# A change to a kernel

A Trainium2 kernel in Tile. Each change is traced through the code before it is run; then its result is given, and at the end why.

## The inputs

The reference program's inputs, by name, type and shape:

~~~text
x: float32 [4, 512, 256]
ctx_1024: float32 [4, 512, 256]
L0_attn_norm_w: float32 [2, 256]
L0_attn_in_proj_w: float32 [2, 1024, 256]
L0_attn_conv_w: float32 [2, 512, 4]
L0_attn_conv_b: float32 [2, 512]
L0_attn_x_proj_w: float32 [2, 48, 512]
L0_attn_dt_w: float32 [2, 512, 16]
L0_attn_dt_b: float32 [2, 512]
L0_attn_A_log: float32 [2, 512, 16]
L0_attn_Dp: float32 [2, 512]
L0_attn_out_w: float32 [2, 256, 512]
L0_xattn_Wq: float32 [256, 256]
L0_xattn_bq: float32 [256]
L0_xattn_Wk: float32 [256, 256]
L0_xattn_bk: float32 [256]
L0_xattn_Wv: float32 [256, 256]
L0_xattn_bv: float32 [256]
L0_xattn_Wo: float32 [256, 256]
L0_xattn_bo: float32 [256]
L0_ffn_Wg: float32 [256, 8]
L0_ffn_Wu: float32 [8, 256, 512]
L0_ffn_Wd: float32 [8, 512, 256]
L0_ffn_W1: float32 [256, 512]
L0_ffn_W2: float32 [512, 256]
~~~

## The kernel

This version passes the check below. Parts that the changes do not touch are left out, as marked.

~~~python
from contextlib import ExitStack
import numpy as np
import concourse.bass as bass
import concourse.tile as tile
from concourse import mybir
from concourse._compat import with_exitstack
from concourse.masks import make_identity
F32 = mybir.dt.float32
I32 = mybir.dt.int32
AF = mybir.ActivationFunctionType
ALU = mybir.AluOpType
AX = mybir.AxisListType
PSUM = bass.MemoryType.PSUM
P = 128
B, L, D = 4, 512, 256
KD = D // P
TB = L // P
NL = 2
EI = 512
NE = EI // P
NS = 16
RK = 16
DBC = RK + 2 * NS
KC = 4
PAD = KC - 1
BETA = 0.6
EPS = 1e-5
NH, HD = 16, 16
HS = 32
NG = NH * HS // P
QSCALE = 1.0 / float(np.sqrt(HD))
NX = 8
FF = 512
NF = FF // P
NTB = B * TB
TOP = 2
ROWS = B * L
NB = B * L * TOP // P + NX - 1
SPARE = NX
C_CW, C_CB, C_DTB, C_DP = 0, KC, KC + 1, KC + 2
NPC = KC + 3
NQ = 4
QP = P // NQ
SQ = NS // NQ
def blocks(ap):
    return ap.rearrange("(c p) f -> p c f", p=P)
@with_exitstack
# ... lines 48 to 73 left out
):
    nc = tc.nc
    const = ctx.enter_context(tc.tile_pool(name="const", bufs=1))
    small = ctx.enter_context(tc.tile_pool(name="small", bufs=4))
    xs = const.tile([P, B, TB, D], F32, name="xs")
    ident = const.tile([P, P], F32, name="ident")
    make_identity(nc, ident)
    neghalf = const.tile([P, TB], F32, name="neghalf")
    nc.vector.memset(neghalf, -0.5)
    def inv_sqrt(var):
        ve = small.tile([P, TB], F32, name="ve")
        nc.vector.tensor_scalar_add(ve, var, EPS)
        rstd = small.tile([P, TB], F32, name="rstd")
        nc.gpsimd.tensor_tensor(rstd, ve, neghalf, ALU.pow)
        return rstd
    def layernorm(dst, src):
        mv = small.tile([P, TB, 2], F32, name="mv")
        for t in range(TB):
            st = small.tile([P, nc.vector.BN_STATS_DIM], F32, name="st")
            nc.vector.bn_stats(st, src[:, t, :])
            nc.vector.bn_aggr(mv[:, t, :], st)
        rstd = inv_sqrt(mv[:, :, 1])
        for t in range(TB):
            nc.vector.tensor_scalar(
                dst[:, t, :], src[:, t, :], mv[:, t, 0:1], rstd[:, t : t + 1], ALU.subtract, ALU.mult
            )
    def transposed(psum, dst, src, evacuate):
        for k in range(KD):
            pt = psum.tile([P, L], F32, tag="mm", name="pt")
            for t in range(TB):
                nc.tensor.transpose(pt[:, t * P : (t + 1) * P], src[:, t, k * P : (k + 1) * P], ident)
            evacuate(dst[:, k, :], pt, k)
    def by_halves(dst, pt, k):
        if k % 2 == 0:
            nc.scalar.copy(dst, pt)
        else:
            nc.vector.tensor_copy(dst, pt)
    kept = ctx.enter_context(tc.tile_pool(name="kept", bufs=1, space=bass.MemoryType.DRAM))
    kept_k = [kept.tile([D, L], F32, name=f"kept_k{b}") for b in range(B)]
    kept_q = [kept.tile([D, L], F32, name=f"kept_q{b}") for b in range(B)]
    kept_v = [kept.tile([L, D], F32, name=f"kept_v{b}") for b in range(B)]
    rows_in = kept.tile([NX * ROWS + SPARE * P, D], F32, name="rows_in")
    def queries(b, bank, new, wqs, bqs):
        xn = new([P, TB, D], "xn")
        mv = small.tile([P, TB, 2], F32, name="mv")
        for t in range(TB):
            st = small.tile([P, nc.vector.BN_STATS_DIM], F32, name="st")
            nc.vector.bn_stats(st, xs[:, b, t, :])
            nc.vector.bn_aggr(mv[:, t, :], st)
            yield False
        low = small.tile([P, TB], F32, name="low")
        nc.vector.tensor_scalar_mul(low, mv[:, :, 0], -1.0)
        rstd = inv_sqrt(mv[:, :, 1])
        nc.gpsimd.tensor_tensor(low, low, rstd, ALU.mult)
        yield True
        for t in range(TB):
            nc.scalar.activation(
                xn[:, t, :], xs[:, b, t, :], AF.Identity, bias=low[:, t : t + 1], scale=rstd[:, t : t + 1]
            )
        yield True
        xnT = new([P, KD, L], "xnT")
        for k in range(KD):
            pt = bank("pt")
            for t in range(TB):
                nc.tensor.transpose(pt[:, t * P : (t + 1) * P], xn[:, t, k * P : (k + 1) * P], ident)
            yield True
            nc.scalar.copy(xnT[:, k, :], pt)
            yield False
        qs = new([P, KD, L], "qs")
        for m in range(KD):
            pq = bank("pq")
            for k in range(KD):
                nc.tensor.matmul(
                    pq, wqs[:, k, m * P : (m + 1) * P], xnT[:, k, :], start=(k == 0), stop=(k == KD - 1)
                )
            yield True
            nc.scalar.activation(qs[:, m, :], pq, AF.Identity, bias=bqs[:, m : m + 1], scale=QSCALE)
            yield False
        nc.sync.dma_start(blocks(kept_q[b]), qs)
        yield False
    with ExitStack() as ph:
        hold = ph.enter_context(tc.tile_pool(name="ssm_hold", bufs=1))
        wp = ph.enter_context(tc.tile_pool(name="ssm_w", bufs=1))
        wp2 = ph.enter_context(tc.tile_pool(name="ssm_w2", bufs=2))
        dram = ph.enter_context(tc.tile_pool(name="ssm_dram", bufs=2, space=bass.MemoryType.DRAM))
        pre1 = ph.enter_context(tc.tile_pool(name="ssm_pre1", bufs=1))
        pre2 = ph.enter_context(tc.tile_pool(name="ssm_pre2", bufs=2))
        pre3 = ph.enter_context(tc.tile_pool(name="ssm_pre3", bufs=3))
        pre4 = ph.enter_context(tc.tile_pool(name="ssm_pre4", bufs=4))
        ring2 = ph.enter_context(tc.tile_pool(name="ssm_ring2", bufs=2))
        ring3 = ph.enter_context(tc.tile_pool(name="ssm_ring3", bufs=3))
        ps_beta = ph.enter_context(tc.tile_pool(name="ssm_ps_beta", bufs=1, space=PSUM))
        ps_v = ph.enter_context(tc.tile_pool(name="ssm_ps_v", bufs=1, space=PSUM))
        ps_y = ph.enter_context(tc.tile_pool(name="ssm_ps_y", bufs=2, space=PSUM))
        ps = ph.enter_context(tc.tile_pool(name="ssm_ps", bufs=2, space=PSUM))
        ph.enter_context(tc.manual_schedule())
        joined = hold.tile([P, QP], F32, name="joined")
        for q in range(NQ):
            rows = slice(q * QP, (q + 1) * QP)
            nc.vector.tensor_copy(joined[rows], ident[rows, rows])
        beta = ps_beta.tile([P, 2, L], F32, name="beta")
        nc.vector.memset(beta, BETA)
        nc.vector.memset(beta[:, :, 0:1], 0.0)
        decays = [hold.tile([P, 2, L], F32, name=f"decay{i}") for i in range(4)]
        for dA in decays:
            nc.vector.memset(dA[:, :, 0:1], 0.0)
        xpads = [hold.tile([P, PAD + L], F32, name=f"xpad{i}") for i in range(2)]
        for t in xpads:
            nc.vector.memset(t[:, 0:PAD], 0.0)
        nothing = hold.tile([P, 2 * D], F32, name="nothing")
        nc.gpsimd.memset(nothing, 0.0)
        def emptied(r, step=8 * P):
            nc.sync.dma_start(
                rows_in[r : r + step, :].rearrange("(p j c) d -> p j (c d)", p=P, c=2),
                nothing.unsqueeze(1).to_broadcast([P, step // P // 2, 2 * D]),
            )
            return r + step
        def keys_values():
            wkv = ring2.tile([P, KD, 2 * D], F32, tag="h", name="wkv")
            nc.sync.dma_start(wkv[:, :, :D], blocks(wkT))
            nc.sync.dma_start(wkv[:, :, D:], blocks(wvT))
            bvs = ring2.tile([P, 2, L], F32, tag="h", name="bvs")
            nc.sync.dma_start(bvs[:, 0, :D], bv.partition_broadcast(P))
            bks = small.tile([P, KD], F32, name="bks")
            nc.sync.dma_start(bks, bk)
            for b in range(B):
                cT = ring3.tile([P, KD, L], F32, tag="m", name="cT")
                nc.sync.dma_start(cT, blocks(ctxT[b]))
                ks = ring3.tile([P, KD, L], F32, tag="hc", name="ks")
                for m in range(KD):
                    pk = ps_y.tile([P, L], F32, tag="y", name="pk")
                    for k in range(KD):
                        nc.tensor.matmul(
                            pk, wkv[:, k, m * P : (m + 1) * P], cT[:, k, :], start=(k == 0), stop=(k == KD - 1)
                        )
                    yield
                    nc.vector.tensor_scalar(ks[:, m, :], pk, bks[:, m : m + 1], None, ALU.add)
                nc.sync.dma_start(blocks(kept_k[b]), ks)
                vs = ring3.tile([P, TB, D], F32, tag="hc", name="vs")
                for t in range(0, TB, 2):
                    pv = ps_y.tile([P, 2, D], F32, tag="y", name="pv")
                    for i in range(2):
                        for k in range(KD):
                            nc.tensor.matmul(
                                pv[:, i, :],
                                cT[:, k, (t + i) * P : (t + i + 1) * P],
                                wkv[:, k, D:],
                                start=(k == 0),
                                stop=(k == KD - 1),
                            )
                    yield
                    nc.vector.tensor_tensor(
                        vs[:, t : t + 2, :], pv, bvs[:, :1, :D].to_broadcast([P, 2, D]), ALU.add
                    )
                nc.sync.dma_start(blocks(kept_v[b]), vs)
        weights = {}
        def load_weights(l):
            nw = wp.tile([P, KD], F32, name="nw")
            nc.sync.dma_start(nw, norm_w[l].rearrange("(k p) -> p k", p=P), allow_slow_non_contiguous=True)
            inw = [None, None]
            inw[0] = wp.tile([P, KD, EI], F32, name="inw0")
            nc.sync.dma_start(inw[0], blocks(in_wT[l])[:, :, :EI])
            chn = wp.tile([P, NE, NPC], F32, name="chn")
            nc.sync.dma_start(chn, blocks(chan[l]))
            xpw = wp.tile([P, NE, DBC], F32, name="xpw")
            nc.sync.dma_start(xpw, blocks(xp_wT[l]))
            dtw = wp.tile([RK, EI], F32, name="dtw")
            nc.sync.dma_start(dtw, dt_wT[l])
            outw = wp2.tile([P, NE, D], F32, name="outw")
            nc.sync.dma_start(outw, blocks(out_wT[l]))
            negA = wp2.tile([P, NE, NQ, SQ], F32, name="negA")
            nc.sync.dma_start(negA, a_log[l])
            nc.scalar.activation(negA, negA, AF.Exp)
            nc.vector.tensor_scalar_mul(negA, negA, -1.0)
            taps = wp.tile([P, NE, KC, P], F32, name="taps")
            diagD = wp2.tile([P, NE, P], F32, name="diagD")
            for e in range(NE):
                for k in range(KC):
                    nc.scalar.activation(taps[:, e, k, :], ident, AF.Copy, scale=chn[:, e, C_CW + k : C_CW + k + 1])
                nc.scalar.activation(diagD[:, e, :], ident, AF.Copy, scale=chn[:, e, C_DP : C_DP + 1])
            weights[l] = nw, inw, chn, xpw, dtw, outw, negA, taps, diagD
        made = {}
        stored = set()
        def bank(name):
            return ps.tile([P, L], F32, tag="mm", name=name)
        def inner(l, half, xnT, m):
            pp = bank("pp")
            for k in range(KD):
                nc.tensor.matmul(
                    pp,
                    weights[l][1][half][:, k, m * P : (m + 1) * P],
                    xnT[:, k, :],
                    start=(k == 0),
                    stop=(k == KD - 1),
                )
            return pp
        def prologue(l, b):
            if b == 0:
                load_weights(l)
            nw, inw, chn, xpw, dtw, outw, negA, taps, diagD = weights[l]
            cur = xs[:, b]
            if l == 0:
                xt = pre1.tile([P, TB, D], F32, tag="xn", name="xt")
                nc.sync.dma_start(xt, blocks(x[b]))
                mv = small.tile([P, TB, 2], F32, name="mv")
                for t in range(TB):
                    st = small.tile([P, nc.vector.BN_STATS_DIM], F32, name="st")
                    nc.vector.bn_stats(st, xt[:, t, :])
                    nc.vector.bn_aggr(mv[:, t, :], st)
                low = small.tile([P, TB], F32, name="low")
                nc.vector.tensor_scalar_mul(low, mv[:, :, 0], -1.0)
                rstd = inv_sqrt(mv[:, :, 1])
                nc.gpsimd.tensor_tensor(low, low, rstd, ALU.mult)
                yield
                for t in range(TB):
                    nc.scalar.activation(
                        cur[:, t, :], xt[:, t, :], AF.Identity, bias=low[:, t : t + 1], scale=rstd[:, t : t + 1]
                    )
            else:
                yield
            yield
            ssq = small.tile([P, TB], F32, name="ssq")
            xn = pre1.tile([P, TB, D], F32, tag="xn", name="xn")
            for t in range(TB):
                nc.scalar.activation(xn[:, t, :], cur[:, t, :], AF.Square, accum_out=ssq[:, t : t + 1])
            yield
            nc.vector.tensor_scalar_mul(ssq, ssq, 1.0 / D)
            rstd = inv_sqrt(ssq)
            yield
            for t in range(TB):
                nc.scalar.activation(xn[:, t, :], cur[:, t, :], AF.Copy, scale=rstd[:, t : t + 1])
            yield
            yield
            xnT = pre1.tile([P, KD, L], F32, name="xnT")
            pts = []
            for k in range(KD):
                pts.append(bank("pt"))
                for t in range(TB):
                    nc.tensor.transpose(pts[k][:, t * P : (t + 1) * P], xn[:, t, k * P : (k + 1) * P], ident)
            yield
            for k in range(KD):
                nc.scalar.activation(xnT[:, k, :], pts[k], AF.Copy, scale=nw[:, k : k + 1])
            xb = [pre3.tile([P, 2, L], F32, name="xb") for _ in range(2)]
            for i in range(2):
                pps = []
                for j in range(2):
                    pps.append(inner(l, 0, xnT, 2 * i + j))
                    yield
                    nc.scalar.copy(xpads[j][:, PAD:], pps[j])
                pcs = []
                for j in range(2):
                    pcs.append(bank("pc"))
                    for k in range(KC):
                        nc.tensor.matmul(
                            pcs[j],
                            taps[:, 2 * i + j, k, :],
                            xpads[j][:, k : k + L],
                            start=(k == 0),
                            stop=(k == KC - 1),
                        )
                    yield
                    e = 2 * i + j
                    nc.scalar.activation(xb[i][:, j, :], pcs[j], AF.Silu, bias=chn[:, e, C_CB : C_CB + 1])
            pd = bank("pd")
            for e in range(NE):
                nc.tensor.matmul(
                    pd[:DBC, :], xpw[:, e, :], xb[e // 2][:, e % 2, :], start=(e == 0), stop=(e == NE - 1)
                )
            yield
            dbc = pre2.tile([DBC, L], F32, name="dbc")
            nc.scalar.copy(dbc, pd[:DBC, :])
            rows = dram.tile([DBC, L], F32, name="rows")
            nc.sync.dma_start(rows, dbc)
            bc = []
            for name, first in (("Bs", RK), ("Cs", RK + NS)):
                t = pre2.tile([P, SQ, L], F32, name=name)
                for q in range(NQ):
                    r = first + q * SQ
                    nc.sync.dma_start(
                        t[q * QP : (q + 1) * QP], rows[r : r + SQ, :].partition_broadcast(QP)
                    )
                bc.append(t)
            wide = dram.tile([2, EI, L], F32, name="wide")
            made[l, b] = [None, xb, wide, bc, xnT]
            pas = {}
            def steps_of(i):
                for j in range(2):
                    e = 2 * i + j
                    pas[e] = bank("pa")
                    nc.tensor.matmul(pas[e], dtw[:, e * P : (e + 1) * P], dbc[:RK, :], start=True, stop=True)
            steps_of(0)
            yield
            for i in range(2):
                big = pre1.tile([P, 2, L], F32, name="big")
                u = pre1.tile([P, 2, L], F32, name="u")
# ... lines 369 to 376 left out
                w = pre1.tile([P, 2, L], F32, name="w")
                nc.scalar.activation(w, u, AF.Identity, bias=1.0)
                ln = pre1.tile([P, 2, L], F32, name="ln")
# ... lines 380 to 399 left out
        def gates(s):
            l, b = s
            z = [pre3.tile([P, 2, L], F32, name="z") for _ in range(2)]
            made[s][0] = z
            if b == 0:
                weights[l][1][1] = wp.tile([P, KD, EI], F32, name="inw1")
                nc.sync.dma_start(weights[l][1][1], blocks(in_wT[l])[:, :, EI:])
            for e in range(NE):
                pz = inner(l, 1, made[s][4], e)
                yield
                nc.scalar.activation(z[e // 2][:, e % 2, :], pz, AF.Silu)
        steps = [(l, b) for l in range(NL) for b in range(B)]
        pairs = [(s, e, q) for s in steps for e in range(NE) for q in (0, 2)]
        units = [(i, n) for i in range(len(pairs)) for n in range(SQ)]
        copies = {}
        def copied(i):
            s, e, q = pairs[i]
            wide = made[s][2]
            copies[i] = []
            for k, name in enumerate(("deltas", "dxs")):
                t = ring2.tile([P, 2, L], F32, name=name)
                src = wide[k, e * P + q * QP : e * P + (q + 2) * QP, :].rearrange("(a p) t -> p a t", a=2)
                for r in range(NQ):
                    nc.sync.dma_start(t[r * QP : (r + 1) * QP], src)
                copies[i].append(t)
        entering = {}
        def decayed(u):
            i, n = units[u]
            s, e, q = pairs[i]
            dA = decays[u % len(decays)]
            for j in range(2):
                nc.scalar.activation(
                    dA[:, j, 1:], copies[i][0][:, j, 1:], AF.Exp, scale=weights[s[0]][6][:, e, q + j, n : n + 1]
                )
        def driven(u):
            i, n = units[u]
            Bs = made[pairs[i][0]][3][0]
            m = ring3.tile([P, 2, L], F32, name="m")
            nc.gpsimd.tensor_tensor(m, copies[i][1], Bs[:, n, :].unsqueeze(1).to_broadcast([P, 2, L]), ALU.mult)
            entering[u] = m
        ys = {}
        projections = []
        def scanned(u):
            v = ps_v.tile([P, 2, L], F32, name="v")
# ... lines 444 to 451 left out
            h = ring2.tile([P, 2, L], F32, name="h")
# ... lines 453 to 461 left out
        def weighted(u, h):
            i, n = units[u]
            Cs = made[pairs[i][0]][3][1]
            hc = ring3.tile([P, 2, L], F32, name="hc")
            nc.gpsimd.tensor_tensor(hc, h, Cs[:, n, :].unsqueeze(1).to_broadcast([P, 2, L]), ALU.mult)
            return hc
        def summed(u, hc):
            i, n = units[u]
            s, e, q = pairs[i]
            if (s, e) not in ys:
                ys[s, e] = ps_y.tile([P, L], F32, name="y")
# ... lines 473 to 476 left out
            for j in range(2):
                nc.tensor.matmul(
                    ys[s, e][(q + j) * QP : (q + j + 1) * QP, :],
                    joined,
                    hc[:, j, :],
                    start=False,
                    stop=(n == SQ - 1),
                )
        def finished(s, e):
            l, b = s
            z = made[s][0]
            gated = z[e // 2][:, e % 2, :]
            nc.vector.tensor_tensor(gated, ys.pop((s, e)), gated, ALU.mult)
            if e < NE - 1:
                return
            made.pop(s)
            projections.append(projected(s, z))
        def projected(s, z):
            l, b = s
            outw = weights[l][5]
            if l == NL - 1:
                xt = pre1.tile([P, TB, D], F32, tag="xn", name="xt")
                nc.sync.dma_start(xt, blocks(x[b]))
            for t in range(0, TB, 2):
                po = ps.tile([P, 2, D], F32, tag="mm", name="po")
                for i in range(2):
                    for k in range(NE):
                        nc.tensor.matmul(
                            po[:, i, :],
                            z[k // 2][:, k % 2, (t + i) * P : (t + i + 1) * P],
                            outw[:, k, :],
                            start=(k == 0),
                            stop=(k == NE - 1),
                        )
                yield
                cur = xs[:, b, t : t + 2, :]
                nc.vector.tensor_tensor(cur, cur, po, ALU.add)
                if l == NL - 1:
                    nc.gpsimd.tensor_tensor(cur, cur, xt[:, t : t + 2, :], ALU.add)
            yield
        meanwhile = keys_values()
        for _ in prologue(*steps[0]):
            next(meanwhile, None)
        for _ in meanwhile:
            pass
        AHEAD = 2
        LEAD = 3
        copied(0)
        copied(1)
        background = iter(())
        for u in range(LEAD):
            decayed(u)
        for u in range(AHEAD):
            driven(u)
        before = None
        empty = 0
        def queried():
            wqs = wp.tile([P, KD, EI], F32, name="inw0")
            nc.sync.dma_start(wqs[:, :, :D], blocks(wqT))
            bqs = wp.tile([P, KD], F32, name="nw")
            nc.sync.dma_start(bqs, bq)
            nc.scalar.mul(bqs, bqs, QSCALE)
            where = {"xn": "big", "xnT": "u", "qs": "w"}
            for b in range(B - 1):
                for later in queries(
                    b, bank, lambda shape, name: pre1.tile(shape, F32, tag=where[name], name=name), wqs, bqs
                ):
                    if later:
                        yield
        for u, (i, n) in enumerate(units):
            s, e, q = pairs[i]
            if u % 13 == 12 and empty < NX * ROWS + SPARE * P:
                empty = emptied(empty)
            if n == 0 and (e, q) == (0, 0):
                for _ in background:
                    pass
                k = steps.index(s)
                foreground = gates(s)
                background = prologue(*steps[k + 1]) if k + 1 < len(steps) else queried()
                slot = 0
            if u + LEAD < len(units):
                i2, n2 = units[u + LEAD]
                if n2 == 0 and i2 + 1 < len(pairs):
                    while pairs[i2 + 1] not in stored:
                        next(background)
                    copied(i2 + 1)
                decayed(u + LEAD)
            if u + AHEAD < len(units):
                driven(u + AHEAD)
            h = scanned(u)
            if n == 1 and q == 0 and u > SQ:
                finished(*pairs[i - 1][:2])
            if projections:
                if next(projections[0], s) is s:
                    projections.pop()
            elif slot > 1 and foreground is not None:
                if next(foreground, s) is s:
                    foreground = None
            if slot > 0 and (slot <= 6 or foreground is None):
                next(background, None)
            slot += 1
            hc = weighted(u, h)
            if before is not None:
                summed(*before)
            before = u, hc
        for _ in background:
            pass
        summed(*before)
        finished(*pairs[-1][:2])
        for _ in projections.pop():
            pass
    route = ctx.enter_context(tc.tile_pool(name="route", bufs=1))
    route2 = ctx.enter_context(tc.tile_pool(name="route2", bufs=2))
    dram = ctx.enter_context(tc.tile_pool(name="tables", bufs=1, space=bass.MemoryType.DRAM))
    wgs = route.tile([P, KD, NX], F32, name="wgs")
    nc.sync.dma_start(wgs, blocks(wg))
    ties_to = route.tile([P, NX, NX], F32, name="ties_to")
    nc.gpsimd.memset(ties_to, 1.0)
    nc.gpsimd.affine_select(
        out=ties_to,
        in_=ties_to,
# ... lines 598 to 603 left out
    every = route.tile([P, P], F32, name="every")
    nc.gpsimd.memset(every, 1.0)
    lower = route.tile([P, P], F32, name="lower")
    nc.gpsimd.affine_select(
        out=lower,
        in_=every,
# ... lines 610 to 615 left out
    region = route.tile([P, NX], F32, name="region")
    nc.gpsimd.iota(region, pattern=[[ROWS, NX]], base=1, channel_multiplier=0, allow_small_or_imprecise_dtypes=True)
    chain = route.tile([P, NX, TB], F32, name="chain")
    nc.gpsimd.memset(chain, 1.0)
    nc.gpsimd.memset(chain[:, :, 0:1], 0.0)
    xnTs = [route.tile([P, KD, L], F32, name=f"xnT{b}") for b in range(B)]
    sel = route.tile([P, B, TB, NX], F32, name="sel")
    rank = route.tile([P, B, TB, NX], F32, name="rank")
    place = route.tile([P, B, TB, NX], F32, name="place")
    portion = route.tile([P, B, TB, 2], F32, name="portion")
    counts = [route.tile([P, NX], F32, name=f"counts{b}") for b in range(B + 1)]
    nc.vector.memset(counts[0], 0.0)
    unit_row = route.tile([P, 1], F32, name="unit_row")
    nc.vector.tensor_reduce(
        unit_row, ident.rearrange("p (j r) -> p j r", r=HS)[:, :, HD : HD + 1].rearrange("p j o -> p o j"), AX.X, ALU.add
    )
    def chained(*steps):
        for s in steps:
            yield from s
    def routed(b, bank):
        one = [P, TB, NX]
        two = [P, TB, NX, NX]
        xn = route2.tile([P, TB, D], F32, name="xn")
        mv = small.tile([P, TB, 2], F32, name="mv")
        for t in range(TB):
            st = small.tile([P, nc.vector.BN_STATS_DIM], F32, name="st")
            nc.vector.bn_stats(st, xs[:, b, t, :])
            nc.vector.bn_aggr(mv[:, t, :], st)
            yield False
        rstd = inv_sqrt(mv[:, :, 1])
        yield False
        for t in range(TB):
            nc.vector.tensor_scalar(
                xn[:, t, :], xs[:, b, t, :], mv[:, t, 0:1], rstd[:, t : t + 1], ALU.subtract, ALU.mult
            )
            if t % 2 == 1:
                yield False
        for k in range(KD):
            pt = bank("pt")
            for t in range(TB):
                nc.tensor.transpose(pt[:, t * P : (t + 1) * P], xn[:, t, k * P : (k + 1) * P], ident)
            yield True
            by_halves(xnTs[b][:, k, :], pt, k)
            yield False
        pg = bank("pg")
        for t in range(TB):
            for k in range(KD):
# ... lines 663 to 668 left out
                )
        yield True
        logits = pg[:, : TB * NX].rearrange("p (t e) -> p t e", e=NX)
        stat = small.tile([P, TB], F32, name="stat")
        prob = small.tile(one, F32, name="prob")
# ... lines 674 to 682 left out
        ahead = route2.tile(two, F32, name="ahead")
        ties = route2.tile(two, F32, name="ties")
# ... lines 685 to 701 left out
        tot = small.tile([P, NX, TB], F32, name="tot")
        nc.vector.tensor_copy(tot, pc[:, n : 2 * n].rearrange("p (t e) -> p e t", e=NX))
        run = small.tile([P, NX, TB], F32, name="run")
# ... lines 705 to 725 left out
        pl = small.tile([P, 2, TB], F32, name="pl")
# ... lines 727 to 729 left out
        at = small.tile([P, 2, TB], I32, name="at")
# ... lines 731 to 741 left out
        share = small.tile(one, F32, name="share")
# ... lines 743 to 746 left out
        hit = small.tile(one, F32, name="hit")
        for c in range(2):
# ... lines 749 to 751 left out
            yield False
    def together(*steps):
        steps = list(steps)
        while steps:
            for s in list(steps):
                if next(s, steps) is steps:
                    steps.remove(s)
    att_act = ctx.enter_context(tc.tile_pool(name="att_act", bufs=2))
    att_w = ctx.enter_context(tc.tile_pool(name="att_w", bufs=1))
    wo = att_w.tile([P, KD, D], F32, name="wo")
    nc.sync.dma_start(wo, blocks(woT))
    bos = att_w.tile([P, D], F32, name="bos")
    nc.sync.dma_start(bos, bo.partition_broadcast(P))
    def projected(b, un, bank, ts=range(TB)):
        for t in ts:
# ... lines 767 to 772 left out
            rec = small.tile([P, NH], F32, name="rec")
            nc.vector.reciprocal(rec, heads[:, :, HD])
            on = att_act.tile([P, NH, HD], F32, name="on")
# ... lines 776 to 782 left out
            oT = att_act.tile([P, KD, P], F32, name="oT")
# ... lines 784 to 791 left out
    with ExitStack() as ph:
        wp = ph.enter_context(tc.tile_pool(name="att_hold", bufs=1))
        ring = ph.enter_context(tc.tile_pool(name="att_ring", bufs=2))
        exps = ph.enter_context(tc.tile_pool(name="att_exp", bufs=5))
        ps = ph.enter_context(tc.tile_pool(name="att_ps", bufs=3, space=PSUM))
        ps_o = ph.enter_context(tc.tile_pool(name="att_ps_o", bufs=1, space=PSUM))
        ph.enter_context(tc.manual_schedule())
        qpads, kpads, vpads, tops = [], [], [], []
        for i in range(2):
            q = wp.tile([P, NG, L], F32, name=f"qpad{i}")
            nc.gpsimd.memset(q, 0.0)
            qpads.append(q)
            k = wp.tile([P, NG, L], F32, name=f"kpad{i}")
# ... lines 805 to 808 left out
        for i in range(2):
            t = wp.tile([P, TB, P], F32, name=f"tops{i}")
            nc.vector.memset(t, 0.0)
            tops.append(t)
            v = wp.tile([P, TB, NH, HS], F32, name=f"vpad{i}")
# ... lines 814 to 816 left out
        wqs = wp.tile([P, KD, D], F32, name="wqs")
        nc.sync.dma_start(wqs, blocks(wqT))
        bqs = wp.tile([P, KD], F32, name="bqs")
        nc.sync.dma_start(bqs, bq)
        nc.scalar.mul(bqs, bqs, QSCALE)
        def fetched(b):
            k, q = kpads[b % 2], qpads[b % 2]
            for dst, src in ((k, kept_k[b]), (q, kept_q[b])):
                rows = src.rearrange("(g j r) t -> j r g t", j=P // HS, r=HD)
                for j in range(P // HS):
                    nc.sync.dma_start(dst[j * HS : j * HS + HD], rows[j])
            v = ring.tile([P, TB, NH, HD], F32, tag="wide", name="v")
            nc.sync.dma_start(v.rearrange("p t h d -> p t (h d)"), blocks(kept_v[b]))
            nc.gpsimd.tensor_copy(vpads[b % 2][:, :, :, :HD], v)
            nc.gpsimd.tensor_tensor(
                xs[:, b], xs[:, b], bos.unsqueeze(1).to_broadcast([P, TB, D]), ALU.add
            )
        def bank(name):
            return ps_o.tile([P, L], F32, tag="mm", name=name)
        LEAD = 10
        lowered = {}
        def flipped(u):
            b, g = divmod(u, NG)
            pt = bank("pt")
            for t in range(TB):
                nc.tensor.transpose(pt[:, t * P : (t + 1) * P], tops[u % 2][:, t, :], ident)
            yield True
            q = ring.tile([P, L], F32, name="q")
            nc.vector.tensor_tensor(q, qpads[b % 2][:, g, :], pt, ALU.add)
            lowered[u] = q
            yield False
        def values(u, kb, o, at):
            b, g = divmod(u, NG)
            for j in range(4):
                nc.tensor.matmul(
                    o[j * HS : (j + 1) * HS, :],
                    vpads[b % 2][:, kb, 4 * g + j, :],
                    at[j // 2][:, j % 2, :],
                    start=(kb == 0),
                    stop=(kb == TB - 1),
                )
        fetched(0)
        held = None
        between = queries(B - 1, bank, lambda shape, name: ring.tile(shape, F32, tag="wide", name=name), wqs, bqs)
        un, outs, at = {}, {}, {}
        n = B * NG * 8
        for s in range(-LEAD, n + 2):
# ... lines 864 to 866 left out
            if k == 2 and g == 0 and 0 <= b < B:
                un[b] = att_act.tile([P, NG, L], F32, name="un")
# ... lines 869 to 877 left out
            if here:
                sT = ps.tile([P, 2, L], F32, tag="pair", name="sT")
# ... lines 880 to 883 left out
            if ahead:
# ... lines 885 to 887 left out
                sc = ps.tile([P, 2, L], F32, tag="pair", name="sc")
# ... lines 889 to 902 left out
            if here:
                a = exps.tile([P, 2, L], F32, name="at")
# ... lines 905 to 911 left out
            if k % 2 == 1:
                u3, k3 = divmod(s - 3, 8)
                if u3 >= 0:
                    if k3 == 0:
                        outs[u3] = ps_o.tile([P, L], F32, tag="o", name="o")
# ... lines 917 to 920 left out
        for _ in between:
            pass
    with ExitStack() as ph:
        hold = ph.enter_context(tc.tile_pool(name="ffn_hold", bufs=1))
        act2 = ph.enter_context(tc.tile_pool(name="ffn_act2", bufs=2))
        act6 = ph.enter_context(tc.tile_pool(name="ffn_act6", bufs=6))
        ps = ph.enter_context(tc.tile_pool(name="ffn_ps", bufs=2, space=PSUM))
        ph.enter_context(tc.manual_schedule())
        up = hold.tile([P, KD, FF], F32, name="up")
        nc.sync.dma_start(up, blocks(w1))
        dn = hold.tile([P, NF, D], F32, name="dn")
        nc.sync.dma_start(dn, blocks(w2))
        wus = hold.tile([P, KD, NX * FF], F32, name="wus")
        wds = hold.tile([P, NF, NX * D], F32, name="wds")
# ... lines 935 to 937 left out
        rows_out = dram.tile([NB * P, D], F32, name="rows_out")
        def shared(b):
            hT = act2.tile([P, NF, L], F32, name="hT")
            for f in range(NF):
                pu = ps.tile([P, L], F32, tag="up", name="pu")
# ... lines 943 to 952 left out
            for t in range(TB):
                pw = ps.tile([P, L], F32, tag="down", name="pw")
# ... lines 955 to 965 left out
        def placed():
            wide = [P, NX, NTB]
            full = hold.tile([P, NTB], F32, name="full")
# ... lines 969 to 971 left out
            nth = hold.tile([P, NB], F32, name="nth")
            nc.gpsimd.iota(nth, pattern=[[1, NB]], base=0, channel_multiplier=0, allow_small_or_imprecise_dtypes=True)
            own = hold.tile([P, NB], F32, name="own")
            nc.gpsimd.iota(own, pattern=[[0, NB]], base=0, channel_multiplier=1, allow_small_or_imprecise_dtypes=True)
            begun = hold.tile(wide, F32, name="begun")
# ... lines 977 to 979 left out
            nblk = hold.tile([P, NX], F32, name="nblk")
            nc.vector.tensor_reduce(nblk, begun, AX.X, ALU.add)
            last = hold.tile([P, NX], F32, name="last")
            nc.vector.tensor_tensor_scan(last, every[:, :NX], nblk, 0.0, ALU.mult, ALU.add)
            past = hold.tile([P, NB, NX], F32, name="past")
# ... lines 985 to 990 left out
            whose = hold.tile([P, NB], F32, name="whose")
            nc.vector.tensor_reduce(whose, past, AX.X, ALU.add)
            which = hold.tile([1, NB], I32, name="which")
            nc.vector.tensor_scalar(which, whose[0:1], float(NX - 1), None, ALU.min)
            nc.vector.tensor_tensor(past, past, nblk.unsqueeze(1).to_broadcast([P, NB, NX]), ALU.mult)
            done = hold.tile([P, NB], F32, name="done")
# ... lines 997 to 999 left out
            source = hold.tile([P, NB], I32, name="source")
            nc.vector.scalar_tensor_tensor(source, whose, float(ROWS), done, ALU.mult, ALU.add)
            return which, source, last, nblk
        def found(last, nblk):
            base = hold.tile([P, NX], F32, name="base")
# ... lines 1005 to 1010 left out
            pl = hold.tile([P, 2, NTB], F32, name="pl")
# ... lines 1012 to 1014 left out
            at = hold.tile([P, 2, NTB], I32, name="at")
# ... lines 1016 to 1018 left out
        def bank(name):
            return ps.tile([P, L], F32, tag=next(turns), name=name)
# ... lines 1021 to 1026 left out
        def fetch(i):
            got[i] = act6.tile([P, D], F32, name="xg")
            nc.gpsimd.indirect_dma_start(
                got[i],
                None,
                rows_in,
                bass.IndirectOffsetOnAxis(source[:, i : i + 1], 0),
                bounds_check=NX * ROWS + SPARE * P - 1,
            )
        def turn(i):
            xg = got.pop(i)
            pt = ps.tile([P, L], F32, tag="turn", name="pt")
            for k in range(KD):
                nc.tensor.transpose(pt[:, k * P : (k + 1) * P], xg[:, k * P : (k + 1) * P], ident)
            turned[i] = act2.tile([P, D], F32, name="xgT")
            nc.vector.tensor_copy(turned[i], pt[:, :D])
        def rise(i):
            experts[i] = nc.tensor.value_load(which[0:1, i : i + 1], min_val=0, max_val=NX - 1)
            xgT = turned.pop(i)
            pu = ps.tile([P, L], F32, tag="up", name="pu")
# ... lines 1047 to 1054 left out
            risen[i] = act2.tile([P, FF], F32, name="h")
            nc.scalar.activation(risen[i], pu, AF.Gelu)
        def flip(i):
            h = risen.pop(i)
            pf = ps.tile([P, L], F32, tag="flip", name="pf")
            for f in range(NF):
                nc.tensor.transpose(pf[:, f * P : (f + 1) * P], h[:, f * P : (f + 1) * P], ident)
            flipped[i] = act2.tile([P, FF], F32, name="hgT")
            nc.vector.tensor_copy(flipped[i], pf)
        def fall(i):
            hgT = flipped.pop(i)
            e = experts.pop(i)
            pw = ps.tile([P, L], F32, tag="down", name="pw")
# ... lines 1068 to 1075 left out
            yg = act2.tile([P, D], F32, name="yg")
# ... lines 1077 to 1081 left out
        at = found(last, nblk)
# ... lines 1083 to 1089 left out
        for b in range(B):
            for t in range(TB):
                xt = xs[:, b, t, :]
                for c in range(2):
                    i = b * TB + t
                    yt = act6.tile([P, D], F32, name=f"yt{c}")
# ... lines 1096 to 1141 left out
def kernel(**inputs):
# ... lines 1143 to 1146 left out
    for name, a in _arranged({k: np.asarray(v) for k, v in inputs.items()}).items():
        a = np.ascontiguousarray(a)
        arrays[f"in_{name}_dram"] = a
        args.append(nc.dram_tensor(f"in_{name}_dram", a.shape, mybir.dt.from_np(a.dtype), kind="ExternalInput").ap())
    args.append(nc.dram_tensor("out_0_dram", (B, L, D), F32, kind="ExternalOutput").ap())
# ... lines 1152 to 1156 left out
~~~

## The check

Each version is built for the chip and then run in the instruction-level simulator with its race detector on. The run must end, and the outputs must be finite and agree with the reference within bounds. A version can fail by a data race, a semaphore race, a deadlock, NaN or inf, wrong values, a read of memory that it has not written, or a refusal by the build. The simulator fills memory that was never written with NaN and refuses most reads of bytes that still belong to an earlier tile. Tile gives a tile its slot at its first write; tiles of one tag take their slots in the order in which the code first writes them, while other ready work may be reordered; a deadlock over slots is found when the kernel is built.

## Change 1, to the kernel above

~~~diff
--- before.py
+++ after.py
@@ -151,6 +151,9 @@
             yield False
         nc.sync.dma_start(blocks(kept_q[b]), qs)
         yield False
+    def chained(*steps):
+        for s in steps:
+            yield from s
     with ExitStack() as ph:
         hold = ph.enter_context(tc.tile_pool(name="ssm_hold", bufs=1))
         wp = ph.enter_context(tc.tile_pool(name="ssm_w", bufs=1))
@@ -188,44 +191,6 @@
                 nothing.unsqueeze(1).to_broadcast([P, step // P // 2, 2 * D]),
             )
             return r + step
-        def keys_values():
-            wkv = ring2.tile([P, KD, 2 * D], F32, tag="h", name="wkv")
-            nc.sync.dma_start(wkv[:, :, :D], blocks(wkT))
-            nc.sync.dma_start(wkv[:, :, D:], blocks(wvT))
-            bvs = ring2.tile([P, 2, L], F32, tag="h", name="bvs")
-            nc.sync.dma_start(bvs[:, 0, :D], bv.partition_broadcast(P))
-            bks = small.tile([P, KD], F32, name="bks")
-            nc.sync.dma_start(bks, bk)
-            for b in range(B):
-                cT = ring3.tile([P, KD, L], F32, tag="m", name="cT")
-                nc.sync.dma_start(cT, blocks(ctxT[b]))
-                ks = ring3.tile([P, KD, L], F32, tag="hc", name="ks")
-                for m in range(KD):
-                    pk = ps_y.tile([P, L], F32, tag="y", name="pk")
-                    for k in range(KD):
-                        nc.tensor.matmul(
-                            pk, wkv[:, k, m * P : (m + 1) * P], cT[:, k, :], start=(k == 0), stop=(k == KD - 1)
-                        )
-                    yield
-                    nc.vector.tensor_scalar(ks[:, m, :], pk, bks[:, m : m + 1], None, ALU.add)
-                nc.sync.dma_start(blocks(kept_k[b]), ks)
-                vs = ring3.tile([P, TB, D], F32, tag="hc", name="vs")
-                for t in range(0, TB, 2):
-                    pv = ps_y.tile([P, 2, D], F32, tag="y", name="pv")
-                    for i in range(2):
-                        for k in range(KD):
-                            nc.tensor.matmul(
-                                pv[:, i, :],
-                                cT[:, k, (t + i) * P : (t + i + 1) * P],
-                                wkv[:, k, D:],
-                                start=(k == 0),
-                                stop=(k == KD - 1),
-                            )
-                    yield
-                    nc.vector.tensor_tensor(
-                        vs[:, t : t + 2, :], pv, bvs[:, :1, :D].to_broadcast([P, 2, D]), ALU.add
-                    )
-                nc.sync.dma_start(blocks(kept_v[b]), vs)
         weights = {}
         def load_weights(l):
             nw = wp.tile([P, KD], F32, name="nw")
@@ -239,19 +204,26 @@
             nc.sync.dma_start(xpw, blocks(xp_wT[l]))
             dtw = wp.tile([RK, EI], F32, name="dtw")
             nc.sync.dma_start(dtw, dt_wT[l])
+            negA = wp2.tile([P, NE, NQ, SQ], F32, name="negA")
+            nc.sync.dma_start(negA, a_log[l])
             outw = wp2.tile([P, NE, D], F32, name="outw")
             nc.sync.dma_start(outw, blocks(out_wT[l]))
-            negA = wp2.tile([P, NE, NQ, SQ], F32, name="negA")
-            nc.sync.dma_start(negA, a_log[l])
             nc.scalar.activation(negA, negA, AF.Exp)
             nc.vector.tensor_scalar_mul(negA, negA, -1.0)
             taps = wp.tile([P, NE, KC, P], F32, name="taps")
             diagD = wp2.tile([P, NE, P], F32, name="diagD")
+            weights[l] = nw, inw, chn, xpw, dtw, outw, negA, taps, diagD
+        def diagonals(l):
+            chn, taps, diagD = weights[l][2], *weights[l][7:]
+            def scaled(dst, column):
+                if l == 0:
+                    nc.gpsimd.tensor_scalar(dst, ident, column, None, ALU.mult)
+                else:
+                    nc.scalar.activation(dst, ident, AF.Copy, scale=column)
             for e in range(NE):
                 for k in range(KC):
-                    nc.scalar.activation(taps[:, e, k, :], ident, AF.Copy, scale=chn[:, e, C_CW + k : C_CW + k + 1])
-                nc.scalar.activation(diagD[:, e, :], ident, AF.Copy, scale=chn[:, e, C_DP : C_DP + 1])
-            weights[l] = nw, inw, chn, xpw, dtw, outw, negA, taps, diagD
+                    scaled(taps[:, e, k, :], chn[:, e, C_CW + k : C_CW + k + 1])
+                scaled(diagD[:, e, :], chn[:, e, C_DP : C_DP + 1])
         made = {}
         stored = set()
         def bank(name):
@@ -268,13 +240,14 @@
                 )
             return pp
         def prologue(l, b):
-            if b == 0:
-                load_weights(l)
-            nw, inw, chn, xpw, dtw, outw, negA, taps, diagD = weights[l]
             cur = xs[:, b]
             if l == 0:
                 xt = pre1.tile([P, TB, D], F32, tag="xn", name="xt")
                 nc.sync.dma_start(xt, blocks(x[b]))
+            if b == 0:
+                load_weights(l)
+            nw, inw, chn, xpw, dtw, outw, negA, taps, diagD = weights[l]
+            if l == 0:
                 mv = small.tile([P, TB, 2], F32, name="mv")
                 for t in range(TB):
                     st = small.tile([P, nc.vector.BN_STATS_DIM], F32, name="st")
@@ -283,27 +256,41 @@
                 low = small.tile([P, TB], F32, name="low")
                 nc.vector.tensor_scalar_mul(low, mv[:, :, 0], -1.0)
                 rstd = inv_sqrt(mv[:, :, 1])
+                rms = small.tile([P, TB], F32, name="rms")
+                nc.gpsimd.tensor_tensor(rms, rstd, rstd, ALU.mult)
+                nc.gpsimd.tensor_tensor(rms, rms, mv[:, :, 1], ALU.mult)
+                nc.gpsimd.tensor_scalar(rms, rms, EPS, None, ALU.add)
+                nc.gpsimd.tensor_tensor(rms, rms, neghalf, ALU.pow)
                 nc.gpsimd.tensor_tensor(low, low, rstd, ALU.mult)
-                yield
+                both = small.tile([P, TB, 2], F32, name="both")
+                nc.gpsimd.tensor_tensor(both[:, :, 0], rstd, rms, ALU.mult)
+                nc.gpsimd.tensor_tensor(both[:, :, 1], low, rms, ALU.mult)
+                yield
+                if b == 0:
+                    diagonals(l)
+                xn = pre1.tile([P, TB, D], F32, tag="big", name="xn")
                 for t in range(TB):
                     nc.scalar.activation(
-                        cur[:, t, :], xt[:, t, :], AF.Identity, bias=low[:, t : t + 1], scale=rstd[:, t : t + 1]
+                        xn[:, t, :], xt[:, t, :], AF.Identity, bias=both[:, t, 1:2], scale=both[:, t, 0:1]
                     )
+                yield
             else:
-                yield
-            yield
-            ssq = small.tile([P, TB], F32, name="ssq")
-            xn = pre1.tile([P, TB, D], F32, tag="xn", name="xn")
-            for t in range(TB):
-                nc.scalar.activation(xn[:, t, :], cur[:, t, :], AF.Square, accum_out=ssq[:, t : t + 1])
-            yield
-            nc.vector.tensor_scalar_mul(ssq, ssq, 1.0 / D)
-            rstd = inv_sqrt(ssq)
-            yield
-            for t in range(TB):
-                nc.scalar.activation(xn[:, t, :], cur[:, t, :], AF.Copy, scale=rstd[:, t : t + 1])
-            yield
-            yield
+                if b == 0:
+                    diagonals(l)
+                yield
+                yield
+                ssq = small.tile([P, TB], F32, name="ssq")
+                xn = pre1.tile([P, TB, D], F32, tag="xn", name="xn")
+                for t in range(TB):
+                    nc.scalar.activation(xn[:, t, :], cur[:, t, :], AF.Square, accum_out=ssq[:, t : t + 1])
+                yield
+                nc.vector.tensor_scalar_mul(ssq, ssq, 1.0 / D)
+                rstd = inv_sqrt(ssq)
+                yield
+                for t in range(TB):
+                    nc.scalar.activation(xn[:, t, :], cur[:, t, :], AF.Copy, scale=rstd[:, t : t + 1])
+                yield
+                yield
             xnT = pre1.tile([P, KD, L], F32, name="xnT")
             pts = []
             for k in range(KD):
@@ -313,6 +300,11 @@
             yield
             for k in range(KD):
                 nc.scalar.activation(xnT[:, k, :], pts[k], AF.Copy, scale=nw[:, k : k + 1])
+            if l == 0:
+                for t in range(TB):
+                    nc.scalar.activation(
+                        cur[:, t, :], xt[:, t, :], AF.Identity, bias=low[:, t : t + 1], scale=rstd[:, t : t + 1]
+                    )
             xb = [pre3.tile([P, 2, L], F32, name="xb") for _ in range(2)]
             for i in range(2):
                 pps = []
@@ -514,45 +506,92 @@
                 if l == NL - 1:
                     nc.gpsimd.tensor_tensor(cur, cur, xt[:, t : t + 2, :], ALU.add)
             yield
-        meanwhile = keys_values()
-        for _ in prologue(*steps[0]):
-            next(meanwhile, None)
-        for _ in meanwhile:
-            pass
+        background = prologue(*steps[0])
+        while pairs[1] not in stored:
+            next(background)
         AHEAD = 2
         LEAD = 3
         copied(0)
         copied(1)
-        background = iter(())
         for u in range(LEAD):
             decayed(u)
         for u in range(AHEAD):
             driven(u)
         before = None
         empty = 0
-        def queried():
-            wqs = wp.tile([P, KD, EI], F32, name="inw0")
-            nc.sync.dma_start(wqs[:, :, :D], blocks(wqT))
+        def kept_from():
+            wqk = wp.tile([P, KD, EI], F32, name="inw0")
+            nc.sync.dma_start(wqk[:, :, :D], blocks(wqT))
+            nc.sync.dma_start(wqk[:, :, D:], blocks(wkT))
             bqs = wp.tile([P, KD], F32, name="nw")
             nc.sync.dma_start(bqs, bq)
             nc.scalar.mul(bqs, bqs, QSCALE)
+            bks = small.tile([P, KD], F32, name="bks")
+            nc.sync.dma_start(bks, bk)
+            room = wp.tile([P, NE, KC, P], F32, name="taps").rearrange("p e k q -> p (e k q)")
+            wv = room[:, : KD * D].rearrange("p (k d) -> p k d", k=KD)
+            nc.sync.dma_start(wv, blocks(wvT))
+            vs = room[:, 2 * D : 6 * D].rearrange("p (t d) -> p t d", t=TB)
+            bvs = room[:1, 6 * D : 7 * D]
+            nc.sync.dma_start(bvs, bv.unsqueeze(0))
+            ones = room[:1, 7 * D : 7 * D + P]
+            nc.vector.memset(ones, 1.0)
             where = {"xn": "big", "xnT": "u", "qs": "w"}
-            for b in range(B - 1):
-                for later in queries(
-                    b, bank, lambda shape, name: pre1.tile(shape, F32, tag=where[name], name=name), wqs, bqs
-                ):
-                    if later:
-                        yield
+            for b in range(B):
+                cT = pre1.tile([P, KD, L], F32, tag="ln", name="cT")
+                nc.sync.dma_start(cT, blocks(ctxT[b]))
+                if b < B - 1:
+                    for later in queries(
+                        b, bank, lambda shape, name: pre1.tile(shape, F32, tag=where[name], name=name), wqk, bqs
+                    ):
+                        if later:
+                            yield
+                else:
+                    yield
+                ks = pre1.tile([P, KD, L], F32, tag="xnT", name="ks")
+                for m in range(KD):
+                    pk = bank("pk")
+                    for k in range(KD):
+                        nc.tensor.matmul(
+                            pk,
+                            wqk[:, k, D + m * P : D + (m + 1) * P],
+                            cT[:, k, :],
+                            start=(k == 0),
+                            stop=(k == KD - 1),
+                        )
+                    yield
+                    nc.scalar.activation(ks[:, m, :], pk, AF.Identity, bias=bks[:, m : m + 1])
+                nc.sync.dma_start(blocks(kept_k[b]), ks)
+                for t in range(0, TB, 2):
+                    pv = ps.tile([P, 2, D], F32, tag="mm", name="pv")
+                    for i in range(2):
+                        for k in range(KD):
+                            nc.tensor.matmul(
+                                pv[:, i, :],
+                                cT[:, k, (t + i) * P : (t + i + 1) * P],
+                                wv[:, k, :],
+                                start=(k == 0),
+                                stop=False,
+                            )
+                        nc.tensor.matmul(pv[:, i, :], ones, bvs, start=False, stop=True)
+                    yield
+                    nc.scalar.copy(vs[:, t : t + 2, :], pv)
+                nc.sync.dma_start(blocks(kept_v[b]), vs)
         for u, (i, n) in enumerate(units):
             s, e, q = pairs[i]
             if u % 13 == 12 and empty < NX * ROWS + SPARE * P:
                 empty = emptied(empty)
             if n == 0 and (e, q) == (0, 0):
-                for _ in background:
-                    pass
                 k = steps.index(s)
+                if k == 0:
+                    for _ in range(2):
+                        next(background)
+                    background = chained(background, prologue(*steps[1]))
+                else:
+                    for _ in background:
+                        pass
+                    background = prologue(*steps[k + 1]) if k + 1 < len(steps) else kept_from()
                 foreground = gates(s)
-                background = prologue(*steps[k + 1]) if k + 1 < len(steps) else queried()
                 slot = 0
             if u + LEAD < len(units):
                 i2, n2 = units[u + LEAD]
@@ -629,9 +668,6 @@
     nc.vector.tensor_reduce(
         unit_row, ident.rearrange("p (j r) -> p j r", r=HS)[:, :, HD : HD + 1].rearrange("p j o -> p o j"), AX.X, ALU.add
     )
-    def chained(*steps):
-        for s in steps:
-            yield from s
     def routed(b, bank):
         one = [P, TB, NX]
         two = [P, TB, NX, NX]
~~~

### Trace

1. The diff, in order.
   - `chained` moves above the first phase.
   - `keys_values` goes, and with it its uses of tags `h`, `m`, `hc`, `y`.
   - `load_weights` swaps the order of `negA` and `outw`. The diagonal writes move to `diagonals(l)`, on GpSimd for layer 0.
   - `prologue` loads `xt` before the weights. For `l == 0` it builds `rms` and `both`, writes `xn` under tag `big`, and delays `cur` until after `xnT`. It also has fewer yields.
   - The start-up runs only until `pairs[1]` is stored.
   - `kept_from` replaces `queried`. It uses tags `inw0`, `nw`, `taps`, `ln`, `xnT`, `big`, `u`, `w` and PSUM tag `mm`.
   - At step 0 two more calls are made and `chained(background, prologue(*steps[1]))` follows.
   - The later `chained` is deleted.

2. `chained` is defined in the enclosing function before the unit loop, and later uses still see it. Closed.

3. `diagonals`: `weights[l]` has nine members, so `weights[l][2], *weights[l][7:]` gives chn, taps, diagD. The call at `b == 0` comes before the first convolution matmul. GpSimd reads `ident` and `chn` and writes `taps` and `diagD`, all in SBUF, which is legal. Closed.

4. Does the fused norm give the old values? `low` is -mean·rstd, so the normalised row has mean 0 and mean square var·rstd². `rms = (rstd·rstd·var + EPS)^-0.5` matches the old `ssq / D` followed by `inv_sqrt`. Then `both` holds scale rstd·rms and bias low·rms. `low` is multiplied by `rstd` before it enters `both[:, :, 1]`. The values agree, and both slots of `both` are written before ScalarE reads them.

5. Is `xs[:, b]` written in time? `cur` is written from `xt` just after `xnT`. The projection of step (0, b) reads it only after that step's gated values, so after the whole prologue. `xt` keeps its tag `xn` slot until `cur` is written. `xn` on tag `big` is read by the transposes before `big` is first written in the later loop. Closed.

6. `kept_from` storage. `taps` holds 4·4·128 = 2048 columns. `wv` uses 0:512, `vs` 512:1536, `bvs` 1536:1792, `ones` 1792:1920, so there is no overlap. `inw0` holds 512 columns: queries in 0:256, keys in 256:512. The bias matmul has K = 1, output [128, 256], with `start=False` after two matmuls of its group. The second group's start clears the bank's bits, but by the Trainium skill's PSUM page it clears bits and not data, and group 0 is complete by then. Closed.

7. `ks` takes tag `xnT`, which has one slot, while `gates` of step (1, 3) still reads the last `xnT`. Does `ks` come early? `queries` yields True six times: after the statistics, after the activations, at two transposes, and at two projections. Call 7 stops after the first `pk` matmul, and call 8 writes `ks`. The loop's rule is `slot > 0 and (slot <= 6 or foreground is None)`.
   - Projection calls: `finished` appends at slot 1. The generator yields at t = 0, at t = 2 and at the end, then stops, so calls fall at slots 1, 2, 3, 4.
   - `gates` is reached only by `elif slot > 1`, so its calls fall at slots 5, 6, 7, 8, 9. Its four matmul groups are written at 5 to 8.
   - Background calls: slots 1 to 6 are calls 1 to 6, and slot 9 is call 7. Call 8 comes at slot 10.
   So `ks` is written after the last gate matmul. Closed for `ks`.

8. The same count must hold for each new `xnT` written by a prologue. In the passing version with l = 0, the yields before the `xnT` write number seven: after `low`, the common yield, after Square, after `inv_sqrt`, two after Copy, and after the transposes. The write is in call 8, at slot 10 where a projection takes slots 1 to 4, behind the gates.

9. After the change with l = 0:
   - call 1 ends at the yield after `both`;
   - call 2 writes `xn` and yields;
   - call 3 does `xnT = pre1.tile(...)`, the eight transposes, and yields;
   - call 4 runs `nc.scalar.activation(xnT[:, k, :], pts[k], AF.Copy, ...)` and goes on to `inner(l, 0, xnT, 0)` before its yield.

10. Trips by hand.
    - Step k = 0: background first finishes prologue (0, 0), whose number of remaining calls depends on unseen lines. There is no projection yet, so gates write matmuls at slots 2 to 5. No finding rests here.
    - Step k = 1, s = (0, 1): `for _ in background: pass` ends prologue (0, 1), then `background = prologue(0, 2)` is fresh. At slot 1, u = 33, n = 1 and q = 0, so `finished((0, 0), 3)` appends a projection, which takes slots 1 to 4. Background calls 1, 2, 3, 4 fall at slots 1, 2, 3, 4. Call 4 writes `xnT` of (0, 2) at slot 4. Gates of (0, 1) first run at slot 5, with `inner(l, 1, made[s][4], e)` reading `xnT` of (0, 1).
    - Step k = 2, with prologue (0, 3), repeats it.
    - Step k = 3 and after: prologues of l = 1 keep seven yields, so they write at slot 10.

11. Can forced calls or other lines move gates earlier? The `while pairs[i2 + 1] not in stored` loop only advances background. `if projections:` excludes the `elif` at slots 1 to 4. Nothing else advances `foreground`.

12. Is a second slot available? `pre1` is `bufs=1`, and `xnT` is a default tag of its own. The write at slot 4 needs the slot of `xnT` (0, 1), and that tile is released only after all its accessors, including gate matmuls written at slots 5 to 8.

13. Can those matmuls run first? The phase is under `tc.manual_schedule()`. On TensorE, `inner(0, 0, xnT, 0)` of call 4 stands ahead of the gate matmul and reads the new `xnT`. The Trainium skill's TensorE page says matmuls keep program order, with only weight loads pulled ahead. Also `pp` and `pz` share tag `mm`, and `pp` is first written earlier. So ScalarE's `xnT` write waits for the gate matmuls, these wait behind the `pp` matmul, and that waits for the `xnT` write. The cycle is closed.

14. Remaining places. `pts` takes both `mm` banks at slot 3, after the second `po` is added in projection call 3, so no cycle comes from there. The two `next(background)` calls at k = 0 depend on yields partly left out, and no claim is made. The removed `keys_values` leaves `kept_k` and `kept_v` to `kept_from`, which is drained before the attention phase fetches them.

15. Weighing: the arithmetic, column layout and `ks` timing all hold. The shortened l = 0 prologue puts the second use of the one `xnT` slot ahead of the gates' reads of the first, at steps (0, 1) and (0, 2), with nothing data-dependent about it. The forecast is a slot deadlock found when the kernel is built.

Verdict before the run: it deadlocks (chance of passing: 7 in 100).

### Result

The version deadlocked.

~~~text
DeadlockException: Deadlock detected!
Tile xnT_1180 (needed by I-1203, InstActivation from kernel.py::302) is waiting for a slot of tag 'xnT' (without tag= or offset=, a tile's tag is its name) of pool 'ssm_pre1' (bufs=1); all of that tag's slots are held by xnT_537.
Tile hc_1268 (needed by I-1269, InstTensorTensor from kernel.py::458) is waiting for a slot of tag 'hc' (without tag= or offset=, a tile's tag is its name) of pool 'ssm_ring3' (bufs=3); all of that tag's slots are held by hc_1191, hc_1214, hc_1245.
Tile deltas_1304 (needed by I-1305, InstDMACopy from kernel.py::415) is waiting for a slot of tag 'deltas' (without tag= or offset=, a tile's tag is its name) of pool 'ssm_ring2' (bufs=2); all of that tag's slots are held by deltas_1080, deltas_1218.
If the tiles on a line above must be live at the same time, raise bufs= for their tag or give some of them another tag.
  line 1188, in kernel: with tile.TileContext(nc) as tc:
~~~

## Trying a fix

Steps 9 to 13 found it: `xnT_1180` is the `xnT` of (0, 2), `I-1203` its first write in call 4, and `xnT_537` that of (0, 1), which the unissued gates still read. The `hc` and `deltas` lines are likely work stalled behind that cycle.

~~~diff
--- before.py
+++ after.py
@@ -274,5 +274,6 @@
                         xn[:, t, :], xt[:, t, :], AF.Identity, bias=both[:, t, 1:2], scale=both[:, t, 0:1]
                     )
-                yield
+                for _ in range(5):
+                    yield
             else:
                 if b == 0:
~~~

With five yields after `xn`, the transposes move to call 7 at slot 9 and the `xnT` write to call 8 at slot 10, behind the gate matmuls of slots 5 to 8. Three more yields would not do: `pts` would hold both `mm` banks at slot 6. No storage is added. Four later calls may make the `stored` loop advance more in step 0. Unseen lines and a fault not yet reached remain the risk. Chance of passing: 84 in 100.

The patched version passed the check.

The run confirms that five yields remove the deadlock and that no further fault shows in the check; the patched version was not run on a chip. The patch cures the fault by restoring the call count. It gives up the earlier place of the transposes in the later batches of layer 0. In batch 0 the start-up loop writes nothing between the calls, so the added yields change no order there. A second `xnT` slot would be another place, if SBUF has room, which is not shown.

## Why change 1 failed

The deciding rule is that a tile takes an earlier tile's slot only after every use of the earlier tile, so no such use may stand behind work that waits for the new tile. The order that closes the cycle of step 13 comes from the code's writing order, which `tc.manual_schedule()` keeps on each engine. Before the change, seven yields protected these lines; the protection was the schedule's count, and no added dependency enforced it.

On a chip. The build stops while the instructions are being ordered, so no program exists and nothing reaches a chip.

The trace in hindsight. The forecast was right, for the right cause. Steps 9 and 10 decided it, and steps 12 and 13 closed the cycle. The result settles that the single slot is not released early. Step 10's trip at k = 0 and the two `next(background)` calls in step 14 rested on left-out lines and were rightly left open. Step 14 is false where it says that no cycle comes from `pts`: from slot 3 its tiles hold both `mm` banks until the `xnT` write frees them, the gates' `pz` needs one of these banks, and the `xnT` write waits for the gates. This second cycle needs no order between matmuls, and the patch removes it too, because `pts` then comes at slot 9. The patched version keeps `kept_from` and the new norm unchanged, which agrees with steps 4, 6 and 7.

To carry over. When the yields of a generator interleaved with others change, recount the call and the slot in which each tile takes over an earlier tile's slot, and compare them with the slot in which another generator writes the earlier tile's last reader. That reader must not stand behind work that waits for the new tile, whether through an engine's order or through the slots of another tag.
